# A change to a kernel

A Trainium2 kernel in Tile. Each change is traced through the code before it is run; then its result is given, and at the end why.

## The inputs

From the reference program:

~~~python
kernel_name = 'mk_conv_preact_d2_conv_nhwc512_b660c7'
def setup_inputs(seed: int = 0):
    np.random.seed(seed)
    _w = jnp.asarray
    def _rec_inputs():
        import jax
        import jax.numpy as jnp
        _gk = jax.random.key(seed)
        x = -0.0002928 + 1 * jax.random.normal(jax.random.fold_in(_gk, 1), (8, 32, 32, 512), jnp.float32)
        return x
    x = _rec_inputs()
    def _L0_conv_setup():
        import jax, jax.numpy as jnp
        import numpy as np
        DIM = 512
        HEAD_DIM = 32
        NUM_HEADS = DIM // HEAD_DIM
        SCALE = HEAD_DIM ** (-0.5)
        key = jax.random.key(seed)
        k1, k2, k3 = jax.random.split(key, 3)
        B, H, W, C = (8, 32, 32, DIM)
        x = jax.random.normal(k1, (B, H, W, C), dtype=jnp.float32)
        w_qkv = jax.random.normal(k2, (C, 3 * C), dtype=jnp.float32) * C ** (-0.5)
        w_proj = jax.random.normal(k3, (C, C), dtype=jnp.float32) * C ** (-0.5)
        b_proj = jnp.zeros((C,), dtype=jnp.float32)
        return {'x': x, 'w_qkv': w_qkv, 'w_proj': w_proj, 'b_proj': b_proj}
    _L0_conv_all = _L0_conv_setup()
    _L0_conv_in = {k: v for k, v in _L0_conv_all.items() if k in ('w_qkv', 'w_proj', 'b_proj', )}
    del _L0_conv_all
    def _L1_conv_setup():
        import jax, jax.numpy as jnp
        import numpy as np
        NUM_HEADS = 4
        KEY_DIM = 128
        def rel_to_abs(rel):
            B, heads, L, ww, dim = rel.shape
            flat = rel.reshape(B, heads, L, ww * (2 * ww - 1))[:, :, :, ww - 1:-1]
            return flat.reshape(B, heads, L, ww, 2 * (ww - 1))[..., :ww]
        def relative_logits(pos_q, pos_emb_w, pos_emb_h):
            q_w = jnp.transpose(pos_q, (0, 3, 1, 2, 4))
            rel_w = jnp.einsum('bhxyd,dr->bhxyr', q_w, pos_emb_w)
            rel_w = rel_to_abs(rel_w)
            q_h = jnp.transpose(pos_q, (0, 3, 2, 1, 4))
            rel_h = jnp.einsum('bhyxd,dr->bhyxr', q_h, pos_emb_h)
            rel_h = rel_to_abs(rel_h)
            rel_h = jnp.transpose(rel_h, (0, 1, 3, 2, 4))
            return rel_w[:, :, :, :, None, :] + rel_h[:, :, :, :, :, None]
        key = jax.random.key(seed)
        ks = jax.random.split(key, 7)
        B, H, W, C = (8, 32, 32, 512)
        emb = NUM_HEADS * KEY_DIM
        stddev = KEY_DIM ** (-0.5)
        return {'x': jax.random.normal(ks[0], (B, H, W, C), jnp.float32), 'Wq': jax.random.normal(ks[1], (C, emb), jnp.float32) * 0.02, 'Wk': jax.random.normal(ks[2], (C, emb), jnp.float32) * 0.02, 'Wv': jax.random.normal(ks[3], (C, emb), jnp.float32) * 0.02, 'Wo': jax.random.normal(ks[4], (emb, emb), jnp.float32) * 0.02, 'pos_emb_w': jax.random.normal(ks[5], (KEY_DIM, 2 * W - 1), jnp.float32) * stddev, 'pos_emb_h': jax.random.normal(ks[6], (KEY_DIM, 2 * H - 1), jnp.float32) * stddev}
    _L1_conv_all = _L1_conv_setup()
    _L1_conv_in = {k: v for k, v in _L1_conv_all.items() if k in ('Wq', 'Wk', 'Wv', 'Wo', 'pos_emb_w', 'pos_emb_h', )}
    del _L1_conv_all
    return {
        "x": x,
        "L0_conv_w_qkv": _L0_conv_in["w_qkv"],
        "L0_conv_w_proj": _L0_conv_in["w_proj"],
        "L0_conv_b_proj": _L0_conv_in["b_proj"],
        "L1_conv_Wq": _L1_conv_in["Wq"],
        "L1_conv_Wk": _L1_conv_in["Wk"],
        "L1_conv_Wv": _L1_conv_in["Wv"],
        "L1_conv_Wo": _L1_conv_in["Wo"],
        "L1_conv_pos_emb_w": _L1_conv_in["pos_emb_w"],
        "L1_conv_pos_emb_h": _L1_conv_in["pos_emb_h"],
    }
~~~

## The kernel

This version passes the check below. Parts that the changes do not touch are left out, as marked.

~~~python
import math
from contextlib import ExitStack, nullcontext
import concourse.bass as bass
import concourse.tile as tile
from concourse import mybir
from concourse.masks import make_identity
from concourse._compat import with_exitstack
F32 = mybir.dt.float32
BF16 = mybir.dt.bfloat16
I32 = mybir.dt.int32
AF = mybir.ActivationFunctionType
ALU = mybir.AluOpType
AX = mybir.AxisListType
PSUM = bass.MemoryType.PSUM
P = 128
# ... lines 16 to 18 left out
BLOCKS = 8
# ... lines 20 to 35 left out
):
    nc = tc.nc
    B, IH, IW, C = x.shape
    N = IH * IW
    CC = C // P
    NT = N // P
    NB = 512
    NH = N // NB
    D0 = 32
    H1, D1 = 4, 128
    HB = P // D0
    xf = x.rearrange("b h w c -> b (h w) c")
    of = out.rearrange("b h w c -> b (h w) c")
    consts = ctx.enter_context(tc.tile_pool(name="consts", bufs=1))
    mem = ctx.enter_context(tc.tile_pool(name="mem", bufs=1))
    small = ctx.enter_context(tc.tile_pool(name="small", bufs=1))
    psum = ctx.enter_context(tc.tile_pool(name="psum", bufs=1, space=PSUM))
    dram = ctx.enter_context(
        tc.tile_pool(name="scratch", bufs=1, space=bass.MemoryType.DRAM)
# ... lines 55 to 63 left out
    def wide_tile(name, shape=None):
        return wide[0][1].tile(shape or [P, NB // P, NB], F32, tag="ps", name=name, bufs=1)
    open_wide()
    def block(name, shape=None, dtype=F32):
        return mem.tile(shape or [P, CC, N], dtype, tag="block", name=name, bufs=BLOCKS)
    def chunks(block):
        return [block[:, i, :] for i in range(CC)]
    def bank(name, shape=None):
        return psum.tile(shape or [P, NB], F32, tag="bank", name=name, bufs=3)
# ... lines 73 to 95 left out
    mvs = [consts.tile([P, 32], F32, tag=f"mv{i}", name=f"mv{i}") for i in range(2)]
    for t in mvs:
        nc.gpsimd.memset(t, 0.0)
    n_checks = B * (CC + H1) * NH
# ... lines 100 to 102 left out
    HC, HN = CC // 2, NB // 2
# ... lines 104 to 106 left out
    class Matrix:
# ... lines 108 to 114 left out
        def add_up(self, engines, store, keep=False):
# ... lines 116 to 121 left out
            ):
                engine = engines[i]
                with tc.issue_after(last_form[0].ins) if engine is nc.vector else nullcontext():
# ... lines 125 to 139 left out
    ORDER = [0, 5, 1, 4, 6, 2, 3]
    FIRST_TWO, LAST_FIVE, LAST_ALONE = [0, 1], [5, 4, 6, 2, 3], [5, 6, 4, 3, 2]
    class Stream:
        def __init__(self, plan):
# ... lines 144 to 149 left out
            for _ in ORDER:
                self.ahead()
        def load(self, n, i):
            with tc.issue_after(self.behind.ins) if self.behind is not None else nullcontext():
                self.fetch(n, i)
        def fetch(self, n, i):
# ... lines 156 to 165 left out
            elif rows:
                for c in range(HC):
                    t = mem.tile([P, HN], F32, tag="w", name=f"w_{m.name}_{n}_{i}_{c}", bufs=16)
                    nc.sync.dma_start(t, src[:, c, :])
                    got.append(t)
            else:
                t = mem.tile([P, HC, P], F32, tag="w", name=f"w_{m.name}_{n}_{i}", bufs=16)
# ... lines 173 to 178 left out
        def take(self, i):
            got = self.tiles.pop((self.at, i)) if self.plan[self.at][2] else self.tiles[self.at, i]
            return got
        def ahead(self):
# ... lines 183 to 185 left out
            use = next(self.uses, None)
            if use is not None:
                self.load(*use)
        def hold(self):
            self.held = True
            return
            yield
        def release(self):
            if self.waiting:
                self.waiting -= 1
                self.held = False
                self.ahead()
                self.held = self.waiting > 0
    put = [None]
    def put_away(xT, name):
        kept = []
        for cc in range(len(xT)):
            d = dram.tile([P, N], F32, tag="kept", name=f"d_{name}_{cc}", bufs=4 * CC)
            put[0] = nc.sync.dma_start(d, xT[cc])
            kept.append(d)
        return kept
    def fetch(kept, x):
        xT = chunks(x)
        for cc in range(CC):
            nc.sync.dma_start(xT[cc], kept[cc])
        return xT
    def by_blocks(dram_rows, at):
        return dram_rows.rearrange("(t j) c -> j t c", j=32)[:, :, at : at + 32]
    def load_blocks(b, cc, h):
        xs = mem.tile([P, NB // 32, 32], F32, tag="row", name=f"xs_{b}_{cc}_{h}", bufs=3)
        for a in range(P // 32):
            nc.sync.dma_start(
                xs[32 * a : 32 * a + 32],
                by_blocks(xf[b, h * NB : (h + 1) * NB, :], cc * P + 32 * a),
            )
        return xs.rearrange("p t i -> p (t i)")
    def statistics(st, xT, cc, name):
        for h in range(NH):
            look_at(st, xT[cc][:, h * NB : (h + 1) * NB], cc, h, name)
    def look_at(st, half, cc, h, name):
        if "mv" not in st:
            st["mv"] = mvs[0]
            mvs.reverse()
        if h == 0:
            st["st"] = small.tile([P, NH, 6], F32, tag=f"st{name[0]}", name=f"st_{name}_{cc}", bufs=1)
        s = st["st"]
# ... lines 232 to 237 stand in the diff
        )
    def group_norm(st, xT, name, after=None, behind=None, out=None, apart=False):
        mv = st.pop("mv")
        def averages(out, src, tag):
            total = small.tile([P, 2], F32, tag=f"total{tag}", name=f"total{tag}_{name}")
            nc.vector.tensor_reduce(
                total, src.rearrange("p (g k) -> p g k", k=GROUP_CHANNELS), axis=AX.X, op=ALU.add
            )
            nc.vector.tensor_scalar(
                out.rearrange("p (g k) -> p g k", k=GROUP_CHANNELS),
                total.unsqueeze(2).to_broadcast([P, 2, GROUP_CHANNELS]),
                1.0 / GROUP_CHANNELS,
                None,
                op0=ALU.mult,
            )
        turned = small.tile([P, 32], F32, tag="turned", name=f"turned_{name}")
        with tc.issue_after(after().ins) if after is not None else nullcontext():
            nc.vector.transpose(turned, mv)
        avg = small.tile([P, 2, 32], F32, tag="avg", name=f"avg_{name}")
        averages(avg[:, 0, :], turned, 0)
        nc.vector.tensor_sub(turned, turned, avg[:, 0, :])
        nc.vector.tensor_mul(turned, turned, turned)
        averages(avg[:, 1, :], turned, 1)
        back = small.tile([P, 2, 32], F32, tag="back", name=f"back_{name}")
        nc.vector.transpose(back.rearrange("p a c -> p (a c)"), avg.rearrange("p a c -> p (a c)"))
        mean = back[:, 0, :CC]
        var = small.tile([P, CC], F32, tag="var", name=f"var_{name}")
        nc.vector.scalar_tensor_tensor(
            var, back[:, 0, CC : 2 * CC], GN_EPS, back[:, 1, :CC], op0=ALU.add, op1=ALU.add
        )
        if apart:
            yield 0
        rstd = small.tile([P, CC], F32, tag="rstd", name=f"rstd_{name}")
        nc.gpsimd.tensor_tensor(rstd, var, neg_half, op=ALU.pow)
        yield 0
        for cc in range(CC):
            with tc.issue_after(behind().ins) if behind is not None else nullcontext():
                nc.vector.tensor_scalar(
                    xT[cc] if out is None else out[cc],
                    xT[cc],
                    mean[:, cc : cc + 1],
                    rstd[:, cc : cc + 1],
                    op0=ALU.subtract,
                    op1=ALU.mult,
                )
            if cc % 2 or apart:
                yield 0
    in_place = [False]
# ... lines 286 to 292 stand in the diff
    exps = [None]
    def by_columns(out, weights, moving, start, stop, open_sum=False):
        for g in range(P // 32):
            columns = slice(32 * g, 32 * g + 32)
            ins = nc.tensor.matmul(
                out[columns, :],
                weights[:, columns],
                moving,
                start=start,
                stop=stop,
                skip_group_check=open_sum,
            )
            if in_place[0]:
                tc.keep_in_program_order(ins)
        in_place[0] = False
    def forming(x, name, room=None, behind=None, into=None):
        a11, a12 = x[:, :HC, :NB], x[:, HC:, :NB]
        a21, a22 = x[:, :HC, NB:], x[:, HC:, NB:]
        if room is not None:
            s1, s2, s4 = [room[:, i, :].rearrange("p (c n) -> p c n", n=NB) for i in range(3)]
        else:
            s1, s2, s4 = [
                mem.tile([P, HC, NB], F32, tag=f"form{i}", name=f"f{i}_{name}", bufs=1)
                for i in (1, 2, 4)
            ]
        fs = [a11, a12, s4, a22, s1, s2, a21]
        if into is not None:
            into.extend(fs)
        for i, (op, out, one, other) in enumerate((
            (nc.vector.tensor_add, s1, a21, a22),
            (nc.vector.tensor_sub, s2, s1, a11),
            (nc.vector.tensor_sub, a21, a11, a21),
            (nc.vector.tensor_sub, s4, a12, s2),
        )):
            late = None
            if behind is not None:
                late = behind[i] if isinstance(behind, tuple) else behind
                late = late() if late is not None else None
            with tc.issue_after(late.ins) if late is not None else nullcontext():
                last_form[0] = op(out, one, other)
            yield 0
# ... lines 334 to 340 left out
    def snapshot(tag, name):
        return mem.tile([P, NB], F32, tag=tag, name=name, bufs=3 if tag == "e1" else 2)
    def taken(fs, u, rows):
        def product(out, i, start):
# ... lines 345 to 349 left out
                for t in range(2):
                    for c in range(HC):
                        by_columns(
                            out[:, t * HN : (t + 1) * HN],
                            f[:, c, (2 * u + t) * P : (2 * u + t + 1) * P],
                            w[c],
                            start and c == 0 and t == 0,
                            c == HC - 1,
                            True,
                        )
            stream.ahead()
        return product
    def seven(fs, u, rows, sink, name, hook=None):
        product = taken(fs, u, rows)
        x = bank(f"x_{name}")
        product(x, 0, True)
        p1 = snapshot("e1", f"p1_{name}")
        nc.scalar.copy(p1, x)
        yield HC
        y = bank(f"y_{name}")
        product(y, 5, True)
        a = snapshot("es1", f"a_{name}")
        reader[0] = begun[0] = nc.vector.tensor_add(a, y, p1)
        sink.early(p1, a)
        yield HC
        product(x, 1, False)
        sink.c11(x)
        yield HC
        product(y, 4, False)
        b = snapshot("es1", f"b_{name}")
        reader[0] = half_done[0] = nc.vector.tensor_add(b, y, p1)
        sink.middle(b)
        yield HC
        z = bank(f"z_{name}")
        product(z, 6, True)
        p7 = snapshot("e1", f"p7_{name}")
        nc.scalar.copy(p7, z)
        yield HC
        product(y, 2, False)
        sink.c12(y, p1)
        if hook is not None:
# ... lines 391 to 397 stand in the diff
        product = taken(fs, u, False)
        x = bank(f"x_{name}")
        product(x, 0, True)
        p1 = snapshot("e1", f"p1_{name}")
        nc.scalar.copy(p1, x)
        yield HC
        product(x, 1, False)
        sink.c11(x)
        yield HC
        return p1
    def five_last(fs, u, sink, name, p1):
        product = taken(fs, u, False)
        y = bank(f"y_{name}")
        product(y, 5, True)
        a = snapshot("es1", f"a_{name}")
        reader[0] = begun[0] = nc.vector.tensor_add(a, y, p1)
        sink.early(p1, a)
        yield HC
        product(y, 4, False)
        b = snapshot("es1", f"b_{name}")
        reader[0] = half_done[0] = nc.vector.tensor_add(b, y, p1)
        sink.middle(b)
        yield HC
        z = bank(f"z_{name}")
        product(z, 6, True)
        p7 = snapshot("e1", f"p7_{name}")
        nc.scalar.copy(p7, z)
        yield HC
        product(y, 2, False)
        sink.c12(y, p1)
        yield HC
        product(z, 3, False)
        sink.c21(z, a)
        sink.c22(b, p7)
        yield HC
    def five_alone(fs, u, sink, name, p1):
        product = taken(fs, u, False)
        y = bank(f"y_{name}")
        in_place[0] = True
        product(y, 5, True)
        a = snapshot("es1", f"a_{name}")
        begun[0] = nc.vector.tensor_add(a, y, p1)
        sink.early(p1, a)
# ... lines 441 to 451 left out
        sink.middle(b)
# ... lines 453 to 455 left out
        sink.c21(z, a)
        sink.c22(b, p7)
# ... lines 458 to 460 left out
        sink.c12(y, p1)
# ... lines 462 to 464 left out
    ):
# ... lines 466 to 472 left out
                for i in range(4):
                    stream.at = base + i % 2
                    if i == 0:
                        in_place[0] = True
                    behind_sums[0] = i > 1
                    yield next(parts[i % 2])
                behind_sums[0] = False
                for part in parts:
                    try:
                        next(part)
                    except StopIteration as end:
                        p1s.append(end.value)
                return
            for u in range(2):
                stream.unit(m, False, u)
                p1s.append((yield from two_first(early, u, sinks[u], f"{name}_{u}")))
        def beside(u):
            if u == 0:
                yield from sums
                return
            with tc.issue_after(begun[0].ins):
                done(0)
            yield 0
        begin, rest = (3, five_alone) if in_turn else (2, five_last)
        ahead = (next(sums) for _ in range(begin))
        if first is not None:
            ahead = chain(at_once(lambda: run(first)), ahead)
        yield from woven(products(), ahead, 0, 1)
        for u in range(2):
            stream.unit(m, False, u)
            yield from woven(rest(fs, u, sinks[u], f"{name}_{u}", p1s[u]), beside(u), 0, 1)
        done(1)
    class Plain:
        def __init__(self, dst, shape=lambda t: t):
            self.dst, self.shape = dst, shape
        def early(self, p1, a):
            pass
        def middle(self, b):
            pass
        def c11(self, x):
            nc.scalar.copy(self.dst[0][0], self.shape(x))
# ... lines 514 to 520 stand in the diff
    class Onto:
        def __init__(self, dst, bias=None, then=lambda n, h: None):
            self.dst, self.bias, self.then = dst, bias, then
        def gather(self, n, h, t):
            part = self.dst[n][h]
            nc.gpsimd.tensor_tensor(part, part, t, op=ALU.add)
        def add(self, n, h, t):
            part = self.dst[n][h]
            if self.bias is None:
                with tc.issue_after(last_form[0].ins) if behind_sums[0] else nullcontext():
                    nc.vector.tensor_add(part, t, part)
            else:
                nc.vector.scalar_tensor_tensor(
                    part, t, self.bias[n], part, op0=ALU.add, op1=ALU.add
                )
            self.then(n, h)
        def early(self, p1, a):
            self.gather(1, 0, p1)
            self.gather(0, 1, a)
        def middle(self, b):
            self.gather(1, 1, b)
        def c11(self, x):
            self.add(0, 0, x)
        def c12(self, y, p1):
            self.add(1, 0, y)
        def c21(self, z, a):
            self.add(0, 1, z)
        def c22(self, b, p7):
            self.add(1, 1, p7)
    def halves(x, u):
        return [[x[n * HC + u][:, h * NB : (h + 1) * NB] for h in range(NH)] for n in range(2)]
    def project_T(fs, m, y, name, units=(0, 1)):
        for u in units:
            stream.unit(m, False, u)
            yield from seven(fs, u, False, Plain(halves(y, u)), f"{name}_{u}")
    def project_rows(fs, m, y, name, hook=None, units=(0, 1)):
        for u in units:
            dst = [
                [y[:, h * (NT // 2) + 2 * u :, n * HN : (n + 1) * HN][:, :2] for h in range(NH)]
                for n in range(2)
            ]
            stream.unit(m, True, u)
            yield from seven(
# ... lines 564 to 566 left out
                Plain(dst, lambda t: t.rearrange("p (t n) -> p t n", n=HN)),
# ... lines 568 to 570 left out
    def normalise(dst, acc_sums, name, engine=nc.gpsimd):
        su = mem.tile([P, NB], F32, tag="rec", name=f"su_{name}", bufs=2)
        nc.scalar.copy(su, acc_sums)
        turned = mem.tile([P, NB], F32, tag="rec", name=f"tu_{name}", bufs=2)
        nc.vector.transpose(turned, su)
        few = turned.rearrange("p (t c) -> p t c", c=32)[:, :, 0]
        multiply(dst, few, few, su, name, engine)
    def added_up(out, esum, name):
        turned = mem.tile([P, NB], F32, tag="rec", name=f"tu_{name}", bufs=2)
# ... lines 580 to 583 left out
    def few_tile(name, n=1):
        return mem.tile([P, n, NB // 32], F32, tag=f"few{n}", name=name, bufs=3 if n == 1 else 1)
    def normalise_few(dst, few, name, engine=nc.gpsimd):
        su = mem.tile([P, NB], F32, tag="rec", name=f"su_{name}", bufs=2)
        multiply(dst, few, few_tile(f"sp_{name}")[:, 0, :], su, name, engine)
    def multiply(dst, few, spare, su, name, engine):
        rec = few_tile(f"rc_{name}")[:, 0, :]
        nc.vector.reciprocal(rec, few)
        at = check_at[0]
# ... lines 593 to 607 left out
        engine.tensor_tensor(dst, dst, su, op=ALU.mult)
    e_room = mem.tile([P, 3, HB, NB], F32, tag="e0", name="e_room", bufs=1)
    turn, sum_at = [0, 1], [2]
    def attention_0(q, k, v, b, blocks=range(NT)):
        steps = [(m, h, j) for m in (0, 2, 1, 3) for h in range(NH) for j in blocks]
        state = {}
        def front(m, h, j):
# ... lines 615 to 627 left out
            at = turn.pop(0)
# ... lines 629 to 636 left out
        def back(m, h, j, e):
            name = f"0_{b}_{m}_{h}_{j}"
            if j == blocks[0]:
                state["acc"] = psum.tile([P, NB], F32, tag="acc", name=f"acc_{name}", bufs=1)
# ... lines 641 to 653 left out
            if j != blocks[0]:
                with tc.issue_after(reader[0].ins) if beside_norm[0] else nullcontext():
# ... lines 656 to 662 left out
            su = psum.tile([P, NB], F32, tag="acc", name=f"sums_{name}", bufs=1)
# ... lines 664 to 673 left out
        for at in steps:
            if "ended" in state:
                finish(*state.pop("ended"))
            e = front(*at)
            if pending is not None:
                back(*pending)
            pending = (*at, e)
            yield 2
        back(*pending)
        yield 1
        finish(*state.pop("ended"))
    def position_logits(q, turned, pos, b):
# ... lines 686 to 690 left out
        for t in range(IW // (2 * G)):
# ... lines 692 to 716 left out
            for _ in range(1 if b == B - 1 else 2):
                yield 0
    class Seeds:
# ... lines 720 to 747 left out
        def load(self, i):
            if i >= H1 * NH * NT:
                return
            group, j = divmod(i, NT)
            h, c = divmod(group, NH)
# ... lines 753 to 755 left out
            if j == 0:
                to = self.columns[group] = mem.tile(
# ... lines 758 to 761 left out
            to = self.rows[i] = self.room[:, at // NH, (at % NH) * NB : (at % NH + 1) * NB]
# ... lines 763 to 765 left out
        def bring(self, to, rows):
            with tc.issue_after(self.last.ins) if self.last is not None else nullcontext():
                self.last = nc.sync.dma_start(to, rows)
        def add_up(self, upto):
            while self.summed < min(upto + 1, H1 * NH * NT):
# ... lines 771 to 775 left out
        def put(self, i, ps):
            self.add_up(i)
            rows = self.rows.pop(i)
            with tc.issue_after(exps[0].ins):
# ... lines 780 to 782 left out
    def attention_1(q, k, v, seeds, b, beside=0, final=False):
        steps = [(h, c, j) for h in range(H1) for c in range(NH) for j in range(NT)]
# ... lines 785 to 809 left out
        def front(i, h, c, j):
            name = f"1_{b}_{h}_{c}_{j}"
            ps = scores.pop(i)
# ... lines 813 to 815 left out
            e = mem.tile([P, NB], F32, tag="e1", name=f"e_{name}", bufs=3)
            with tc.issue_after(seeds.copied.ins):
                exps[0] = nc.scalar.activation(e, ps, AF.Exp, scale=1.0 / math.sqrt(D1))
            return e
        def back(h, c, j, e):
            name = f"1_{b}_{h}_{c}_{j}"
            aside = (h * NH + c + 1) * NT <= beside
# ... lines 823 to 826 left out
            with tc.issue_after(scored[0].ins):
# ... lines 828 to 834 left out
            if j == 1:
                state["esum"] = (
                    mem.tile([P, NB], F32, tag="es1", name=f"es_{name}", bufs=2)
# ... lines 838 to 845 left out
            with tc.issue_after(seeds.copied.ins):
                nc.scalar.copy(q[:, h, c * NB : (c + 1) * NB], acc)
            state["ended"] = (h, c, state["esum"])
        def finish(h, c, esum):
# ... lines 850 to 856 left out
            ins = nc.tensor.matmul(su, fold_flat, few, start=True, stop=True)
            tc.keep_in_program_order(ins)
# ... lines 859 to 863 left out
        for i, at in enumerate(steps):
# ... lines 865 to 869 left out
            if pending is not None:
                back(*pending)
# ... lines 872 to 874 left out
            if "ended" in state:
                ending = [finish(*state.pop("ended"))]
# ... lines 877 to 883 left out
        back(*pending)
        yield 0
        last = finish(*state.pop("ended"))
        for _ in range(3):
# ... lines 888 to 890 left out
            yield 0
        ends.append(closing())
        state["pool"].__exit__(None, None, None)
        open_wide()
    def load(b, st):
        x = xT = None
        parts = [(cc, h) for cc in range(CC) for h in range(NH)]
        if b > 1:
            yield from load_apart(b, st)
            return
        with tc.issue_after(put[0].ins):
            ahead = [load_blocks(b, *parts[i]) for i in range(2)]
        for i, (cc, h) in enumerate(parts):
            xs = ahead.pop(0)
            if i + 2 < len(parts):
                ahead.append(load_blocks(b, *parts[i + 2]))
            if h == 0:
                yield 0
            if x is None:
                x = block(f"x0T_{b}")
                xT = chunks(x)
            nc.vector.transpose(xT[cc][:, h * NB : (h + 1) * NB], xs)
            if h == NH - 1:
                statistics(st, xT, cc, f"0_{b}")
        yield 0
        st["kept"] = put_away(xT, f"0_{b}")
        yield from group_norm(st, xT, f"0_{b}")
        fs = st["xn"] = []
        done, read = lambda: summed[0], lambda: half_done[0]
        sums = st["sums0"] = forming(x, f"xn0_{b}", behind=(done, read, read, done), into=fs)
        yield next(sums)
        yield 0
        for _ in range(2):
            yield next(sums)
    def turn_ahead(b, st):
        parts = [(cc, h) for cc in range(CC) for h in range(NH)]
        ahead = [load_blocks(b, *parts[0])]
        st["kept"] = [
            dram.tile([P, N], F32, tag="kept", name=f"d_0_{b}_{cc}", bufs=4 * CC) for cc in range(CC)
        ]
        for i, (cc, h) in enumerate(parts):
# ... lines 932 to 938 stand in the diff
        st["x0"] = []
        st["norm0"] = group_norm(st, st["x0"], f"0_{b}", behind=lambda: added[0], apart=True)
        for _ in range(2):
            yield next(st["norm0"])
    def load_apart(b, st):
        x = block(f"x0T_{b}")
        st["x0"].extend(chunks(x))
        for kept, xT in zip(st["kept"], st["x0"]):
            with tc.issue_after(stream.behind.ins):
                nc.sync.dma_start(xT, kept)
            yield 0
        yield from st.pop("norm0")
        late, later_on = lambda: added[0], lambda: begun[0]
        fs = st["xn"] = []
        sums = st["sums0"] = forming(x, f"xn0_{b}", behind=(late, late, late, later_on), into=fs)
        for _ in range(3):
            yield next(sums)
    def load_first(st):
        rows = block("x_rows", [P, NT, C])
        for t in range(NT):
            queue = nc.scalar if t % 2 else nc.sync
            queue.dma_start(rows[:, t, :], xf[0, t * P : (t + 1) * P, :])
        for m in (WV0, WQ0, WK0):
# ... lines 962 to 967 stand in the diff
                banks = [whole[:, cc, :] for cc in range(CC)]
            else:
                banks = [bank(f"turned_1_{cc}") for cc in range(CC - 1)]
                banks.append(psum.tile([P, NB], F32, tag="acc", name="turned_1", bufs=1))
            for t in range(NT // NH):
                for cc in range(CC):
                    nc.tensor.transpose(
                        banks[cc][:, t * P : (t + 1) * P],
                        rows[:, h * (NT // NH) + t, cc * P : (cc + 1) * P],
                        ident,
                    )
# ... lines 979 to 989 stand in the diff
        st["xn"] = forms(xn, "xn0_0")
    def before_first(st):
        fs = st["xn"]
        st["v"] = block("v0_0", [P, NT, C])
        yield from project_rows(fs, WV0, st["v"], "v0_0", units=(0,))
        st["q0"] = block("q0_0")
        st["q"] = chunks(st["q0"])
        st["k"] = chunks(block("k0_0"))
        yield from project_T(fs, WQ0, st["q"], "q0_0", (0,))
        yield from project_T(fs, WK0, st["k"], "k0_0", (0,))
    def attention_first(st):
        values = project_rows(st["xn"], WV0, st["v"], "v0_0", units=(1,))
        steps = attention_0(st["q"], st["k"], st["v"], 0, [0, 1, 4, 5, 2, 3, 6, 7])
        for at, cost in enumerate(steps):
            if at < NT // 2:
                for _ in range(2):
                    next(values, None)
            yield cost
    def rest_of_first(st):
        fs = st.pop("xn")
        yield from project_T(fs, WQ0, st["q"], "q0_0", (1,))
        yield from project_T(fs, WK0, st["k"], "k0_0", (1,))
    def before_0(b, st, hook=None):
        fs = st["xn"]
        st["q0"] = block(f"q0_{b}")
        st["q"] = chunks(st["q0"])
        yield from woven(
            project_T(fs, WQ0, st["q"], f"q0_{b}"),
            chain(ends.pop() if ends else (), st.pop("sums0", ())),
            0,
            2 * len(ORDER),
            (0, 2),
        )
        st["k"] = chunks(block(f"k0_{b}"))
        yield from project_T(fs, WK0, st["k"], f"k0_{b}", (0,) if b == 1 else (0, 1))
        st["v"] = block(f"v0_{b}", [P, NT, C])
        yield from project_rows(fs, WV0, st["v"], f"v0_{b}", hook)
    def other_keys(b, st):
        yield from project_T(st["xn"], WK0, st["k"], f"k0_{b}", (1,))
    def after_0(b, st, hook=None):
        x = st["x1"] = block(f"x1T_{b}")
        xT = fetch(st["kept"], x)
# ... lines 1032 to 1035 left out
        def done(u):
            def look(u=u):
                for n in range(2):
                    statistics(st, xT, n * HC + u, f"1_{b}")
            if b == B - 1 and u:
# ... lines 1041 to 1048 left out
        fs = st.pop("ao0")
# ... lines 1050 to 1053 left out
    def norm_1(b, st, after=None, behind=None):
        xT = chunks(st["x1"])
        if "look" in st:
            with tc.issue_after(begun[0].ins):
                st.pop("look")()
        st["kept"] = put_away(xT, f"1_{b}")
        yield from group_norm(st, xT, f"1_{b}", after, behind)
    def sums_1(b, st):
        fs = st["xn1"] = []
        done = lambda: summed[0]
        sums = st["sums1"] = forming(
            st.pop("x1"), f"xn1_{b}", behind=(done, done, done, lambda: half_done[0]), into=fs
        )
        for _ in range(2):
            yield next(sums)
    def second(b, st):
        if "xn1" in st:
            fs, sums = st.pop("xn1"), st.pop("sums1")
        else:
            fs, sums = forms(st.pop("x1"), f"xn1_{b}"), iter(())
        q = st["ao"] = block(f"q1_{b}")
        turned = block(f"turned_{b}")
        def turn_over(u):
            for m in (u, u + HC):
                for h in range(NH):
                    with tc.issue_after(exps[0].ins):
                        nc.scalar.copy(
                            turned[:, m, :].rearrange("p (y h x) -> p h y x", h=NH, y=IW)[:, h],
# ... lines 1082 to 1086 left out
        yield from woven(queries(0), sums, 0, len(ORDER), (0, 3))
        yield from woven(queries(1), turn_over(0), 1, 1)
# ... lines 1089 to 1091 left out
        keys_and_values = chain(
# ... lines 1093 to 1098 left out
        def begin_spread():
            seeds.append(Seeds(pos, b, block(f"slots_{b}") if b == B - 1 else None))
            yield 0
        yield from woven(
            keys_and_values, chain(turn_over(1), position_logits(q, turned, pos, b), begin_spread()), 0, 1
# ... lines 1104 to 1108 left out
    def after_1(b, st, hook=None):
        fs = st.pop("ao1")
        xT = fetch(st["kept"], block(f"x2T_{b}"))
# ... lines 1112 to 1117 left out
    def put_out(b, st, xT, u):
        def put(n, h):
            m = n * HC + u
            ot = mem.tile([P, NB], F32, tag="row", name=f"ot_{b}_{m}_{h}", bufs=3)
            late = b == B - 2
            with tc.issue_after(added[0].ins) if late else nullcontext():
                nc.vector.transpose(ot, xT[m][:, h * NB : (h + 1) * NB])
            ot = ot.rearrange("p (t i) -> p t i", i=32)
            for a in range(P // 32):
                queue = nc.scalar if b == B - 1 and a % 2 else nc.sync
# ... lines 1128 to 1133 left out
        return put_later if b == B - 2 else put
    def late_output(st):
        for put in st.pop("late"):
            put()
            yield 0
    def after_last(b, st):
        x = st["ao"]
        xT = fetch(st["kept"], block(f"x2T_{b}"))
        sinks = [Onto(halves(xT, u), then=put_out(b, st, xT, u)) for u in range(2)]
        run(
            in_two_parts(
                x, WO, sinks, f"wo_{b}", behind=(None, None, None, lambda: begun[0]), in_turn=True,
                first=ends.pop(),
            )
        )
    def woven(main, side, start, gap, places=(0,)):
        for at, cost in enumerate(main):
            if at >= start and (at - start) % gap in places:
                cost += next(side, 0)
            yield cost
        yield from side
    def run(part):
        for _ in part:
            pass
    def side_by_side(first, rest, total, alone=0):
        steps = CC * NH * NT + 1 - alone
        done = 0
        at = -alone
        for _ in first:
            at += 1
            while done * steps < total * at:
                cost = next(rest, None)
# ... lines 1166 to 1169 left out
        run(rest)
# ... lines 1171 to 1174 left out
    def chain(*parts):
        for part in parts:
            yield from part
# ... lines 1178 to 1185 left out
    def later(part, *args):
        yield from part(*args)
    PRODUCT = 2 * len(ORDER) * HC
# ... lines 1189 to 1192 left out
    def units(m, rows=False):
        return [(m, rows, u, ORDER) for u in range(2)]
# ... lines 1195 to 1197 left out
    plan = [(m, m is WV0, u, ORDER) for u in range(2) for m in (WV0, WQ0, WK0)]
    for b in range(B + 1):
# ... lines 1200 to 1207 left out
        if b + 1 < B:
            plan += FIRST if b else units(WQ0) + units(WK0)[:1] + units(WV0, True)
    plan += in_parts(WO, LAST_ALONE)
    states = [{} for _ in range(B)]
    ends = []
    load_first(states[0])
# ... lines 1214 to 1219 left out
        yield 0
    def other_sums():
        for m in (WP, WQ1, WK1, WV1, WO):
            m.fetch(nc.gpsimd)
            m.add_up([nc.gpsimd] * 4, nc.gpsimd)
            yield 0
    run(woven(before_first(states[0]), key_sums(), 3, 1))
    for b in range(B + 1):
        rest, total = [], 0
        s = [None] * 2 + states + [None] * 2
        past, last, here, coming = s[b : b + 4]
        incoming = load(b + 1, coming) if coming is not None else iter(())
        def forms_0(b=b, st=here):
            st["ao0"] = forms(st["q0"], f"ao0_{b}")
        def forms_0_apart(b=b, st=here):
            st["ao0"] = yield from forming(st["q0"], f"ao0_{b}", behind=lambda: added[0])
        def forms_past(b=b, st=past):
            forms_1(b - 2, st)
        if last is not None:
            if past is not None:
                norm = norm_1(
                    b - 1,
                    last,
                    after=lambda: half_done[0],
                    behind=lambda: (summed if here is not None else reader)[0],
                )
                if coming is not None:
                    norm = chain(norm, later(sums_1, b - 1, last))
            else:
                norm = norm_1(b - 1, last, after=lambda: summed[0], behind=lambda: begun[0])
            first = after_0(b - 1, last, forms_past if past is not None else None)
            if ends:
                first = woven(first, ends.pop(), 0, 1)
            rest.append(first if past is not None else with_norm(first))
            total += PRODUCT
            if past is not None:
                rest.append(with_norm(woven(later(after_1, b - 2, past), norm, 3, 14, (0, 3, 6, 8, 9))))
                total += PRODUCT
            else:
                rest.append(chain(woven(other_keys(b, here), norm, 1, 1), marked()))
# ... lines 1260 to 1267 stand in the diff
            attention = later(
                lambda st, steps: attention_1(
                    *st.pop("at"), steps, here is None
                ),
                last,
                H1 * NT if shared else 0,
            )
            if shared:
                attention = woven(
                    (int(at < H1 * NT) for at, _ in enumerate(attention)),
                    forms_0_apart(),
                    H1 * NT + NT + 5,
                    NT,
                    (0, 1),
                )
                total += H1 * NT
            if here is None:
                incoming = later(late_output, past)
            if here is not None and coming is not None:
                rest.append(woven(attention, incoming, 3, 8, (0, 4)))
            else:
                rest.append(woven(attention, incoming, 4, 5))
        else:
            rest.append(woven(rest_of_first(here), incoming, 0, 1))
# ... lines 1292 to 1297 stand in the diff
            side_by_side(attention_first(here), chain(*rest), total, NT // 2)
        elif here is not None:
            side_by_side(attention_0(here["q"], here["k"], here["v"], b), chain(*rest), total)
        else:
            run(chain(*rest))
    after_last(B - 1, states[B - 1])
    close_wide()
    worst = small.tile([P, 1], F32, tag="worst", name="worst")
    with tc.issue_after(begun[0].ins):
        nc.vector.tensor_reduce(worst, checks, axis=AX.X, op=ALU.max)
    bad = small.tile([P, 1], F32, tag="bad", name="bad")
    nc.vector.tensor_scalar(bad, worst, SUM_BOUND, None, op0=ALU.is_gt)
    pool = ctx.enter_context(tc.tile_pool(name="verdict_room", bufs=1, space=PSUM))
    pf = pool.tile([P, 1], F32, tag="pf", name="pf", bufs=1)[:D0]
    nc.tensor.matmul(pf, ones, bad, start=True, stop=True)
    nc.vector.tensor_copy(flag[:D0], pf)
def both_paths(tc: tile.TileContext, *args: bass.AP):
    with tc.tile_pool(name="verdict", bufs=1) as verdict:
        flag = verdict.tile([P, 1], I32, tag="flag", name="flag")
        quick_path(tc, *args, flag)
        bad = tc.nc.values_load(flag[0:1, 0:1], min_val=0, max_val=P)
        with tc.If(bad > 0):
            general_path(tc, *args)
@with_exitstack
def general_path(
    ctx: ExitStack,
    tc: tile.TileContext,
    x: bass.AP,
    w_qkv: bass.AP,
    w_proj: bass.AP,
    b_proj: bass.AP,
    Wq: bass.AP,
    Wk: bass.AP,
    Wv: bass.AP,
    Wo: bass.AP,
    pos_w: bass.AP,
    pos_h: bass.AP,
    out: bass.AP,
):
    nc = tc.nc
    B, IH, IW, C = x.shape
    N = IH * IW
    CC = C // P
    NT = N // P
    NB = 512
    NH = N // NB
    H0, D0 = 16, 32
    H1, D1 = 4, 128
    HB = P // D0
    xf = x.rearrange("b h w c -> b (h w) c")
    of = out.rearrange("b h w c -> b (h w) c")
    consts = ctx.enter_context(tc.tile_pool(name="g_consts", bufs=1))
    big = ctx.enter_context(tc.tile_pool(name="g_big", bufs=5))
    work = ctx.enter_context(tc.tile_pool(name="g_work", bufs=2))
    small = ctx.enter_context(tc.tile_pool(name="g_small", bufs=4))
# ... lines 1353 to 1355 left out
    def load_weight(w, name, chunks=1):
        t = consts.tile([P, CC, w.shape[1]], F32, tag=name, name=name)
        src = w.rearrange("(cc p) n -> p cc n", p=P)
        n = w.shape[1] // chunks
# ... lines 1360 to 1400 left out
    def evacuate(dst, src, scale=None):
        turn[0] ^= 1
        if turn[0]:
            if scale is None:
                nc.scalar.copy(dst, src)
            else:
                nc.scalar.mul(dst, src, scale)
        elif scale is None:
            nc.vector.tensor_copy(dst, src)
        else:
            nc.vector.tensor_scalar_mul(dst, src, scale)
    def load_transposed(b):
        xT = big.tile([P, CC, N], F32, tag="big", name="g_xT")
# ... lines 1414 to 1429 left out
    def group_norm(xT, name):
        mv = small.tile([P, CC, 2], F32, tag="mv", name=f"mv_{name}")
        for cc in range(CC):
            st = small.tile([P, NH, 6], F32, tag="st", name=f"st_{name}_{cc}")
            for h in range(NH):
                nc.vector.bn_stats(st[:, h, :], xT[:, cc, h * NB : (h + 1) * NB])
            nc.vector.bn_aggr(mv[:, cc, :], st.rearrange("p h s -> p (h s)"))
        pm = ps_a.tile([P, CC], F32, tag="pa", name=f"pm_{name}")
        nc.tensor.matmul(pm, gavg, mv[:, :, 0], start=True, stop=True)
        mean = small.tile([P, CC], F32, tag="mean", name=f"mean_{name}")
        nc.vector.tensor_copy(mean, pm)
        off = small.tile([P, CC], F32, tag="off", name=f"off_{name}")
        nc.vector.tensor_sub(off, mv[:, :, 0], mean)
        nc.vector.tensor_mul(off, off, off)
        nc.vector.tensor_add(off, off, mv[:, :, 1])
        pv = ps_a.tile([P, CC], F32, tag="pa", name=f"pv_{name}")
        nc.tensor.matmul(pv, gavg, off, start=True, stop=True)
        var = small.tile([P, CC], F32, tag="var", name=f"var_{name}")
        nc.vector.tensor_scalar_add(var, pv, GN_EPS)
        rstd = small.tile([P, CC], F32, tag="rstd", name=f"rstd_{name}")
        nc.gpsimd.tensor_tensor(rstd, var, neg_half, op=ALU.pow)
        xn = big.tile([P, CC, N], F32, tag="big", name=f"xn_{name}")
        for cc in range(CC):
            nc.vector.tensor_scalar(
                xn[:, cc, :],
                xT[:, cc, :],
                mean[:, cc : cc + 1],
                rstd[:, cc : cc + 1],
# ... lines 1458 to 1461 left out
    def project_T(xn, w, col0, name, scale=None):
        yT = big.tile([P, CC, N], F32, tag="big", name=name)
        for m in range(CC):
            for h in range(NH):
# ... lines 1466 to 1490 left out
    def softmax_rows(ps, rsum, name):
        nmax = small.tile([P, 1], F32, tag="nmax", name=f"nmax_{name}")
# ... lines 1493 to 1496 left out
    def transpose_rows(e, dst, name):
        for g in range(NT // 4):
# ... lines 1499 to 1502 left out
            evacuate(dst[:, 4 * g : 4 * g + 4, :], pt)
    def attention_0(qT, kT, v, b):
# ... lines 1505 to 1507 left out
        def front(m, it, p):
            name = f"0_g_{m}_{it}_{p}"
            if p == 0:
                state[m, it] = (
                    small.tile([P, HB], F32, tag="rsum", name=f"rs_{name}"),
# ... lines 1513 to 1516 left out
            for h in range(NH):
# ... lines 1518 to 1530 left out
        def back(m, it, p, es):
# ... lines 1532 to 1550 left out
            rinv = small.tile([P, HB], F32, tag="rinv", name=f"ri_{name}")
# ... lines 1552 to 1561 left out
        for at in pairs:
            es = front(*at)
            if pending is not None:
                back(*pending)
            pending = (*at, es)
        back(*pending)
# ... lines 1568 to 1601 left out
    def attention_1(qT, kT, v, posT, b):
        aoT = big.tile([P, CC, N], F32, tag="big", name=f"ao1_g")
        QT = 2
        steps = [(h, it) for h in range(H1) for it in range(NT)]
        state = {}
        def front(h, it):
            name = f"1_g_{h}_{it}"
            if it % QT == 0:
                state[h, it // QT] = (
                    small.tile([P, QT], F32, tag="rsum", name=f"rs_{name}"),
# ... lines 1612 to 1616 left out
            for k in range(NH):
# ... lines 1618 to 1626 left out
        def back(h, it, e):
# ... lines 1628 to 1642 left out
            rinv = small.tile([P, QT], F32, tag="rinv", name=f"ri_{name}")
# ... lines 1644 to 1655 left out
        for at in steps:
            e = front(*at)
            if pending is not None:
                back(*pending)
            pending = (*at, e)
        back(*pending)
        return aoT
    def one_batch(b):
        xT = load_transposed(b)
# ... lines 1665 to 1669 left out
        for m in range(CC):
            for h in range(NH):
# ... lines 1672 to 1708 left out
    with tc.For_i(0, B, 1) as i:
# ... lines 1710 to 1722 left out
def kernel(**inputs):
# ... lines 1724 to 1728 left out
    for name in _INS:
        a = np.ascontiguousarray(inputs[name])
        arrays[f"in_{name}"] = a
        args.append(
            nc.dram_tensor(f"in_{name}", a.shape, mybir.dt.from_np(a.dtype), kind="ExternalInput").ap()
        )
    args.append(nc.dram_tensor("out_0", arrays["in_x"].shape, F32, kind="ExternalOutput").ap())
# ... lines 1736 to 1739 left out
~~~

## The check

Each version is built for the chip and then run in the instruction-level simulator with its race detector on. The run must end, and the outputs must be finite and agree with the reference within bounds. A version can fail by a data race, a semaphore race, a deadlock, NaN or inf, wrong values, a read of memory that it has not written, or a refusal by the build. The simulator fills memory that was never written with NaN and refuses most reads of bytes that still belong to an earlier tile. Tile gives a tile its slot at its first write; tiles of one tag take their slots in the order in which the code first writes them, while other ready work may be reordered; a deadlock over slots is found when the kernel is built. The race detector takes semaphore waits and drains, with what follows from them, as order. Queue order serves between TensorE's matmuls and transposes, except in the row-tile case below; on another engine it does not order a compute instruction's write after an earlier compute instruction's read, whatever the distance. It also counts as data races, when nothing orders them, two engines on one PSUM bank and 32-partition quadrant, reads included; two matmuls from different row tiles of one tiling mode into one bank and quadrant; and two Pool instructions in which different Q7 cores both read or both write the same 16 partitions, the cores being counted from each operand's start partition. A wait on an engine's compute instruction covers its earlier compute instructions. Most reads of SBUF or PSUM bytes last written under another tensor's name are refused, padding included.

## Change 1, to the kernel above

~~~diff
--- before.py
+++ after.py
@@ -232,6 +232,8 @@
         nc.vector.bn_stats(s[:, h, :], half)
         if h < NH - 1:
             return
+        aggregate(st, s, cc)
+    def aggregate(st, s, cc):
         nc.vector.bn_aggr(
             st["mv"][:, : 2 * CC].rearrange("p (s c) -> p c s", c=CC)[:, cc, :],
             s.rearrange("p h s -> p (h s)"),
@@ -286,7 +288,7 @@
     behind_sums = [False]
     begun = [None]
     half_done = [None]
-    reader = [None]
+    reader, closed = [None], [None]
     summed = [None]
     beside_norm = [False]
     added = [None]
@@ -391,7 +393,7 @@
             hook()
         yield HC
         product(z, 3, False)
-        sink.c21(z, a)
+        closed[0] = sink.c21(z, a) or closed[0]
         sink.c22(b, p7)
         yield HC
     def two_first(fs, u, sink, name):
@@ -514,7 +516,7 @@
         def c12(self, y, p1):
             nc.vector.tensor_add(self.dst[1][0], self.shape(y), self.shape(p1))
         def c21(self, z, a):
-            nc.vector.tensor_add(self.dst[0][1], self.shape(z), self.shape(a))
+            return nc.vector.tensor_add(self.dst[0][1], self.shape(z), self.shape(a))
         def c22(self, b, p7):
             s = self.shape
             nc.gpsimd.tensor_tensor(self.dst[1][1], s(b), s(p7), op=ALU.add)
@@ -932,7 +934,8 @@
             if i + 1 < len(parts):
                 ahead.append(load_blocks(b, *parts[i + 1]))
             t = mem.tile([P, NB], F32, tag="row", name=f"xt_{b}_{cc}_{h}", bufs=3)
-            nc.vector.transpose(t, ahead.pop(0))
+            with tc.issue_after((closed if h == 0 else half_done)[0].ins):
+                nc.vector.transpose(t, ahead.pop(0))
             look_at(st, t, cc, h, f"0_{b}")
             nc.sync.dma_start(st["kept"][cc][:, h * NB : (h + 1) * NB], t)
             yield 0
@@ -962,6 +965,9 @@
             m.fetch(nc.sync)
         x = block("x0T_0")
         xT = chunks(x)
+        looks = mem.tile([P, NB], F32, tag="row", name="looks", bufs=3)
+        looks = looks[:, : CC * NH * 6].rearrange("p (c h s) -> p c h s", c=CC, s=6)
+        looks = [looks[:, cc] for cc in range(CC)]
         for h in range(NH):
             if h == 0:
                 whole = wide_tile("turned_0")
@@ -979,11 +985,14 @@
             for cc in (0, 2, 1, 3):
                 part = xT[cc][:, h * NB : (h + 1) * NB]
                 nc.scalar.copy(part, banks[cc])
+                nc.vector.bn_stats(looks[cc][:, h, :], banks[cc])
         idle = wide_tile("idle")
         for t in range(6):
             nc.tensor.matmul(idle[:, t % CC, :], ident, rows[:, t, :], start=True, stop=True)
+        st["mv"] = mvs[0]
+        mvs.reverse()
         for cc in (0, 2, 1, 3):
-            statistics(st, xT, cc, "0_0")
+            aggregate(st, looks[cc], cc)
         st["kept"] = put_away(xT, "0_0")
         xn = block("xn0_0")
         run(group_norm(st, xT, "0_0", out=chunks(xn)))
@@ -1260,8 +1269,6 @@
                 total += PRODUCT // 2
             rest.append(later(second, b - 1, last))
             total += SECOND
-            if coming is not None:
-                rest = [woven(chain(*rest), later(turn_ahead, b + 1, coming), 3, 6)]
             if past is not None and coming is not None:
                 total -= 1
             shared = here is not None and coming is None
@@ -1292,6 +1299,9 @@
             total += PRODUCT
         if coming is not None:
             before = later(before_0, b + 1, coming, forms_0 if last is not None else None)
+            if b + 2 < B:
+                n = len(ORDER)
+                before = woven(before, later(turn_ahead, b + 2, states[b + 2]), n - 1, n, (0, 4))
             rest.append(before if last is not None else woven(before, other_sums(), 2, 7))
             total += 3 * PRODUCT - PRODUCT // 2
         if b == 0:
~~~

### Trace

1. The diff in order.
 - `look_at` is split: its `bn_aggr` moves into `aggregate(st, s, cc)`.
 - `closed = [None]` is added.
 - `seven` stores the result of `sink.c21(z, a)` in `closed[0]`, and `Plain.c21` now returns its instruction.
 - In `turn_ahead` the transposes gain an edge behind `closed` or `half_done`.
 - In `load_first` a tile `looks` of tag "row" (bufs=3) takes `bn_stats` straight from the PSUM banks. `st["mv"]` is set by hand and `aggregate` replaces `statistics`.
 - In the main loop `turn_ahead(b + 1)` is no longer woven with after_0/after_1/second.
 - Instead `turn_ahead(b + 2)` is woven into `before_0(b + 1)`, with start 6, gap 7 and places (0, 4). This moves the uses of `small` tags turned, avg, back, var, rstd, total, of tag "row", of the DRAM tag "kept" and of `mvs`.

2. `aggregate` and `looks`. `looks[:, : CC * NH * 6]` is 4*2*6 = 48 of 512 columns. The rearrange gives [P, 4, 2, 6], and `looks[:, cc]` is [P, 2, 6], the same shape as the tile `st` of `look_at`. For h = 0 and h = 1 and each cc, `bn_stats(looks[cc][:, h, :], banks[cc])` writes 6 columns, so all 12 exist before `s.rearrange("p h s -> p (h s)")` reads them. Only these columns are read, and under the same tile name. Shapes close.

3. Does `bn_stats` on a PSUM bank collide with `nc.scalar.copy(part, banks[cc])`? The Trainium skill's PSUM page says that ScalarE and VectorE reads of one bank and quadrant collide, but VectorE may read PSUM. Tile serialises any two engines on one bank of a tensor, so the pair is ordered. It is one PSUM input to an SBUF output, which is legal.

4. `st["mv"] = mvs[0]; mvs.reverse()` is what `look_at` did at first use. Both `mvs` tiles are zeroed by the memset, and `group_norm` pops "mv" and reads it in its first step. "looks" is released after the last `aggregate`; the "row" tiles of `load(1)` come after it in code. This closes.

5. Can `closed[0]` be None at its first `.ins`? The first `turn_ahead` is for batch 2, in iteration 0. `before_first` has run `seven` with `Plain` sinks by then, so `closed[0]` and `half_done[0]` are both set. `Onto.c21` returns None, and `or closed[0]` keeps the earlier value. The edges point at earlier instructions, so they close no cycle by themselves.

6. Coverage of the move. Iteration b=0 traces turn_ahead(2), b=1 traces turn_ahead(3), and b=5 traces turn_ahead(7), since `b + 2 < B` with B = 8. `load_apart(b)` is entered for b > 1, as `incoming = load(b + 1, coming)`: load(2) in iteration 1, load(7) in iteration 6. Each "kept", "x0" and "norm0" exists before its use. No KeyError arises.

7. "row" tiles in `turn_ahead`. The order is xs_0, then xs_1, t_0, xs_2, t_1 and so on over three slots. xs_2 takes the slot of xs_0, which is free after the first transpose. t_1 takes that of xs_1, after its own read? A fourth live tile would be needed for that doubt to matter: at the write of t_1 the live tiles are xs_1, xs_2 and t_1, with t_0 released after its `bn_stats` and its DMA. Three slots suffice, so t_1 takes the slot of t_0.

8. What does `turn_ahead` leave open? Its tail reads `st["norm0"] = group_norm(st, st["x0"], ..., apart=True)` and `for _ in range(2): yield next(st["norm0"])`. The first next writes `turned`, `avg`, `back` and `var` and stops at `if apart: yield 0`. The second writes `rstd` and stops. The loop `for cc in range(CC)` that reads `mean = back[:, 0, :CC]` and `rstd` runs only at `yield from st.pop("norm0")` in `load_apart`. So `back_0_2` and `rstd_0_2` stay live from turn_ahead(2) until load(2).
 The pool is `small = ... tile_pool(name="small", bufs=1)`, and `back` and `rstd` are allocated with tags "back" and "rstd" and no bufs of their own. Each tag has one slot, shared by every group norm.

9. Which other group norm now falls in that interval? Iteration 0 traces `turn_ahead(2)` inside `before`; `woven` drains its side at the end, so `back_0_2` and `rstd_0_2` are first written there. Iteration 1 has last = states[0], past = None, here = states[1], coming = states[2].
 - It builds `norm = norm_1(0, last, ...)` and appends `chain(woven(other_keys(b, here), norm, 1, 1), marked())`.
 - Then `later(second, 0, last)` is appended.
 - Then `woven(attention, incoming, ...)` is appended, with incoming = load(2).
 - `chain(*rest)` runs these in that order.

 `norm_1(0)` runs `group_norm`, which writes `back_1_0` and `rstd_1_0`. Their slots are held by `back_0_2` and `rstd_0_2`, whose last readers are the four `tensor_scalar` of load(2), later in code.

10. Could reordering save it, with the normalisation of batch 2 issued first? Those `tensor_scalar` read and write `st["x0"]`, which are chunks of `block(f"x0T_2")`, filled by DMA in `load_apart`. The tag is "block" with bufs=BLOCKS=8, and tiles of one tag are first written in code order. `second(0)` allocates `q1_0` and `turned_0` of the same tag before `load_apart` allocates `x0T_2`. `q1_0` is the projection of the forms of "x1", which `norm_1(0)` normalises with `rstd_1_0`.
 The chain is: `back_1_0` waits for the release of `back_0_2`; that waits for the normalisation of `x0T_2`; its first write waits for that of `q1_0`; that needs `x1` normalised; that needs `back_1_0`. The cycle closes. Extra edges, such as `behind=lambda: added[0]`, only add to it.

11. Did the earlier placement have this overlap? There `turn_ahead(b + 1)` was woven with start 3 and gap 6. Its eight parts took the places 3 to 45, so its norm came near step 51. `norm_1` runs beside `after_1`, or beside `other_keys` in iteration 1, well before that. load(b+1) followed in the same iteration with no group norm between. The single slot sufficed; the removed block was what kept the two norms apart.

12. Remaining places. `mvs` alternates, and each is consumed in the first step of its norm, so no third user overlaps. The "kept" tiles are in DRAM: at most, the four for x0 of one batch and those of the other live batches gain a longer life; the cycle of step 10 does not depend on that.

13. Weighing. The PSUM reads, `looks` and `closed` close. The fault is the one-slot tags "back" and "rstd" held across `norm_1` of the next iteration, which forms a wait cycle through the "block" tag on every schedule. It is met when the kernel is built, before any value is computed. The forecast is a deadlock over slots.

Verdict before the run: it deadlocks (chance of passing: 5 in 100).

### Result

The version deadlocked.

~~~text
DeadlockException: Deadlock detected!
Tile back_1_0_3079 (needed by I-3080, InstStreamTranspose from kernel.py::264) is waiting for a slot of tag 'back' of pool 'small' (bufs=1); all of that tag's slots are held by back_0_2_2631.
Tile w_k1_18_1_3442 (needed by I-3443, InstDMACopy from kernel.py::173) is waiting for a slot of tag 'w' of pool 'mem' (bufs=16); all of that tag's slots are held by w_k1_18_0_3401, w_k1_18_5_3429, w_q1_16_0_3028, w_q1_16_1_3108, w_q1_16_2_3178, w_q1_16_3_3189, w_q1_16_4_3121, w_q1_16_5_3056, w_q1_16_6_3151, w_q1_17_0_3226, w_q1_17_1_3266, w_q1_17_2_3347, w_q1_17_3_3373, w_q1_17_4_3293, w_q1_17_5_3254, w_q1_17_6_3335.
Tile acc_0_1_1_1_0_5099 (needed by I-5100, InstMatmult from kernel.py::647) is waiting for a slot of tag 'acc' of pool 'psum' (bufs=1); all of that tag's slots are held by sums_0_1_1_0_5075.
If the tiles on a line above must be live at the same time, raise bufs= for their tag or give some of them another tag.
  line 1746, in kernel: with tile.TileContext(nc) as tc:
~~~

## Trying a fix

Steps 8 to 10 found it: `back_1_0` waits for the one 'back' slot, held by `back_0_2`; 'w' and 'acc' back up behind it. Starting the norm in `load_apart`, beside its readers, mends 'back' and 'rstd' without new space.

~~~diff
--- before.py
+++ after.py
@@ -942,7 +942,7 @@
         st["x0"] = []
         st["norm0"] = group_norm(st, st["x0"], f"0_{b}", behind=lambda: added[0], apart=True)
+    def load_apart(b, st):
         for _ in range(2):
             yield next(st["norm0"])
-    def load_apart(b, st):
         x = block(f"x0T_{b}")
         st["x0"].extend(chunks(x))
~~~

`back_0_2` and `rstd_0_2` are now first written after `norm_1(0)` has read its own, so one slot each suffices. The mean and variance wait in `mvs` instead: `turn_ahead` and `after_0` take the two tiles alternately, and `load_apart` reads one before the next `turn_ahead` reuses it. A later slot fault hidden by the first remains the main risk. Chance of passing: 80 in 100.

The patched version passed the check.

The run confirms that one slot each of `back` and `rstd` suffices once `load_apart` starts the norm; the patched version was not run on a chip. The patch cures the fault. Transposes, `bn_stats` and `bn_aggr` stay ahead, but the averages and `rstd` of batches 2 to 7 no longer run beside `before_0`.

## Why change 1 failed

The deciding rule, one slot per tag with first writes in code order, comes from the code and the check's statement. A suspended norm keeps its slots until its readers run, however long that is.

The starting kernel was protected by weaving `turn_ahead(b + 1)` into the same iteration as its load, with no other group norm between.

On a chip. The build stops while the instructions are being ordered, so no program exists and nothing reaches a chip.

The trace in hindsight. The forecast was right. Steps 8 to 10 decided it, and they hold.

Step 11's "well before that" rests partly on left-out lines: the steps of `after_0` and the body of `with_norm` are not printed. Its own count holds: eight pulls from 3 by 6 end at 45, and the norm starts at 51.

The trap on `rstd`, also named, is not in the message; freeing only `back` was not run. The patched version has neither, since both tiles are now first written in `load_apart`. Its pass also answers, for the check, the doubts about `looks`, `closed` and the "kept" tiles, whose lines stand unchanged.

To carry over. When a change moves the first half of a suspended generator earlier, list the tiles it leaves live at the yield and count the other tiles of their tags that the code writes before the second half. Where the tiles that stay live until the second half hold all of a tag's slots and the code writes another tile of that tag before it, the second half must be able to run without anything that depends on the tile left waiting, its turn in other tags included.
